# A change to a kernel

A Trainium2 kernel in raw Bass. Each change is traced through the code before it is run; then its result is given, and at the end why.

## The inputs

From the reference program:

~~~python
kernel_name = 'mk_prb_d1_jaxref_r4_77c3dc'
_drawn_inputs = setup_inputs
def setup_inputs(seed: int=0):
    np.random.seed(seed)
    _w = jnp.asarray
    def _L0_attn_setup():
        import jax, jax.numpy as jnp
        import numpy as np
        B, S, DIN, DIM = (1, 1024, 256, 256)
        NH, NKV = (16, 4)
        HD = DIM // NH
        GS = NH // NKV
        key = jax.random.key(seed)
        ks = jax.random.split(key, 5)
        def w(k, shape, fan_in):
            return jax.random.normal(k, shape, jnp.float32) * fan_in ** (-0.5)
        return {'x': jax.random.normal(ks[0], (B, S, DIN), jnp.float32), 'wq': w(ks[1], (DIM, DIN), DIN), 'wk': w(ks[2], (NKV * HD, DIN), DIN), 'wv': w(ks[3], (NKV * HD, DIN), DIN), 'wo': w(ks[4], (DIM, DIM), DIM)}
    _L0_attn_in = _L0_attn_setup()
    def _L0_ffn_setup():
        import jax, jax.numpy as jnp
        import numpy as np
        B, N, D = (4, 1024, 256)
        E, S, F = (16, 64, 512)
        DO = 256
        EPS = 1e-05
        def _layernorm(x, g, b):
            mu = jnp.mean(x, axis=-1, keepdims=True)
            var = jnp.mean(jnp.square(x - mu), axis=-1, keepdims=True)
            return (x - mu) * jax.lax.rsqrt(var + EPS) * g + b
        key = jax.random.key(seed)
        ks = jax.random.split(key, 8)
        d = {'x': jax.random.normal(ks[0], (B, N, D), dtype=jnp.float32), 'norm_g': jnp.ones((D,), jnp.float32), 'norm_b': jnp.zeros((D,), jnp.float32), 'slot_g': jnp.ones((D,), jnp.float32), 'slot_b': jnp.zeros((D,), jnp.float32), 'scale': jnp.ones((1,), jnp.float32), 'slot_embeds': jax.random.normal(ks[1], (E, S, D), jnp.float32) / np.sqrt(D), 'Wg': jax.random.normal(ks[2], (E, D, F), jnp.float32) * np.sqrt(2.0 / (D + F)), 'bg': jnp.zeros((E, F), jnp.float32), 'Wu': jax.random.normal(ks[3], (E, D, F), jnp.float32) * np.sqrt(2.0 / (D + F)), 'bu': jnp.zeros((E, F), jnp.float32), 'Wd': jax.random.normal(ks[4], (E, F, DO), jnp.float32) * np.sqrt(2.0 / (F + DO)), 'bd': jnp.zeros((E, DO), jnp.float32)}
        return d
    _L0_ffn_in = _L0_ffn_setup()
    _d = {'L0_attn_x': _L0_attn_in['x'], 'L0_attn_wq': _L0_attn_in['wq'], 'L0_attn_wk': _L0_attn_in['wk'], 'L0_attn_wv': _L0_attn_in['wv'], 'L0_attn_wo': _L0_attn_in['wo'], 'L0_ffn_norm_g': _L0_ffn_in['norm_g'], 'L0_ffn_norm_b': _L0_ffn_in['norm_b'], 'L0_ffn_slot_g': _L0_ffn_in['slot_g'], 'L0_ffn_slot_b': _L0_ffn_in['slot_b'], 'L0_ffn_scale': _L0_ffn_in['scale'], 'L0_ffn_slot_embeds': _L0_ffn_in['slot_embeds'], 'L0_ffn_Wg': _L0_ffn_in['Wg'], 'L0_ffn_bg': _L0_ffn_in['bg'], 'L0_ffn_Wu': _L0_ffn_in['Wu'], 'L0_ffn_bu': _L0_ffn_in['bu'], 'L0_ffn_Wd': _L0_ffn_in['Wd'], 'L0_ffn_bd': _L0_ffn_in['bd']}
    _x0 = _d['L0_attn_x']
    _d['L0_attn_x'] = jax.random.normal(jax.random.fold_in(jax.random.key(seed), 1), (4, 2048, 256), dtype=_x0.dtype)
    del _x0
    return _d
def setup_inputs(seed=0):
    import zlib
    import numpy as np
    out = dict(_drawn_inputs(seed))
    spreads = {'L0_ffn_norm_g': (1.0, 0.2),
     'L0_ffn_norm_b': (0.0, 0.1),
     'L0_ffn_slot_g': (1.0, 0.2),
     'L0_ffn_slot_b': (0.0, 0.1),
     'L0_ffn_bg': (0.0, 0.1),
     'L0_ffn_bu': (0.0, 0.1),
     'L0_ffn_bd': (0.0, 0.1)}
    factors = {}
    for name, (base, spread) in spreads.items():
        noise = np.random.default_rng([zlib.crc32(name.encode()), seed]).standard_normal(out[name].shape)
        drawn = base * np.exp(spread * noise) if base else spread * noise
        out[name] = jnp.asarray(drawn.astype(out[name].dtype))
    for name, factor in factors.items():
        out[name] = (out[name] * factor).astype(out[name].dtype)
    return out
~~~

## The kernel

This version passes the check below. Parts that the changes do not touch are left out, as marked.

~~~python
from contextlib import ExitStack
import concourse.bass as bass
from concourse import mybir
ALU = mybir.AluOpType
ACT = mybir.ActivationFunctionType
AX = mybir.AxisListType
F32 = mybir.dt.float32
BF16 = mybir.dt.bfloat16
F32R = mybir.dt.float32r
RMAX = bass.bass_isa.ReduceOp.max
P = 128
B, S, D = 4, 2048, 256
NH, NKV, HD = 16, 4, 16
GS = NH // NKV
E, SL, F = 16, 64, 512
NS = E * SL
DK = D // P
EPS = 1e-5
LOW = -3.0e38
TOK = B * S
CH = 512
TPC = CH // P
CPB = S // CH
NCH = TOK // CH
TPB = S // P
SB = NS // P
Q_PART = (0, 0, 1)
K_PART = (0, 1, 0)
KR = HD * len(Q_PART)
RG = 64
NRG = P // RG
HL = GS // NRG
VW = 32
class Alloc:
    def __init__(self, nc, ctx, tag):
        self.nc, self.ctx, self.tag = nc, ctx, tag
    def sb(self, name, shape, dt=F32):
        return self.ctx.enter_context(self.nc.sbuf_tensor(f"{self.tag}_{name}", shape, dt))
    def ps(self, name, shape, dt=F32):
        return self.ctx.enter_context(self.nc.psum_tensor(f"{self.tag}_{name}", shape, dt))
    def sem(self, name):
        return self.ctx.enter_context(self.nc.semaphore(f"{self.tag}_{name}"))
def wait_apart(eng, sem, value, passed):
    eng.wait_ge(sem, value)
    eng.sem_inc(passed, 1)
def prepare(nc, w, io):
    with ExitStack() as ctx:
# ... lines 48 to 56 left out
        loaded, zeroed, made = a.sem("loaded"), a.sem("zeroed"), a.sem("made")
# ... lines 58 to 60 left out
        NLOAD = 13
# ... lines 62 to 77 left out
        with nc.Block() as block:
# ... lines 79 to 96 left out
            @block.gpsimd
            def _(pool):
                nc.gpsimd.memset(w["power"][:], -0.5).then_inc(zeroed, 1)
                nc.gpsimd.memset(ident[:], 0.0).then_inc(zeroed, 1)
                pool.wait_ge(zeroed, 2)
                nc.gpsimd.affine_select(out=ident[:], in_=ident[:], compare_op=ALU.not_equal, fill=1.0, base=0,
                                        pattern=[[-1, P]], channel_multiplier=1).then_inc(made, 1)
                nc.gpsimd.memset(w["causal"][:], 0.0).then_inc(zeroed, 1)
                nc.gpsimd.memset(w["ones"][:].bitcast(F32), 1.0).then_inc(zeroed, 1)
                pool.wait_ge(zeroed, 4)
                tri = w["causal"][:, CH - P:CH]
                nc.gpsimd.affine_select(out=tri, in_=tri, compare_op=ALU.is_ge, fill=LOW, base=0,
                                        pattern=[[-1, P]], channel_multiplier=1).then_inc(made, 1)
                pool.wait_ge(step, 2 * SB)
                nc.gpsimd.tensor_scalar(rs[:], mv[:, :, 1], EPS, None, ALU.add).then_inc(made, 1)
                pool.wait_ge(made, 3)
                nc.gpsimd.tensor_tensor(rs[:], rs[:], w["power"][:], ALU.pow).then_inc(rooted, 1)
            @block.vector
            def _(dve):
                n = 0
                def after(ins):
                    nonlocal n
                    ins.then_inc(step, 1)
                    n += 1
# ... lines 121 to 160 left out
            def _(pe):
                pe.wait_ge(made, 2)
                pe.wait_ge(loaded, 16 * (NLOAD + 1))
                for i, (parts, dest, _) in enumerate(jobs):
                    if i == 6:
                        pe.wait_ge(scaled, SB)
                    if i >= 8:
                        pe.wait_ge(kept, i - 7)
                    for src, rows, col in parts:
                        last = nc.tensor.transpose(bank[:, i % 8, col:col + rows], src, ident[0:rows, 0:rows])
                    last.then_inc(turned, 1)
def project(nc, w, io, scr):
    with ExitStack() as ctx:
# ... lines 174 to 188 left out
        sem = a.sem
# ... lines 190 to 198 left out
        NOUT = 6
        LAST = NCH - 1
# ... lines 201 to 204 left out
        def steps(step, eng):
            step(0, 0, 0)
            step(1, 0, 1)
            with eng.Fori(1, NCH // 2 - 2) as j:
                for q in range(2):
                    step(2 * j + q, j, q)
            for i in range(NCH - 4, NCH):
                step(i, i // 2, i % 2)
        known = lambda i: isinstance(i, int)
        with nc.Block() as block:
# ... lines 215 to 220 left out
                def chunk(i, j, q):
                    sp.wait_ge(y_ready, i * TPC + TPC)
                    sp.dma_start(scr["y"][i], y[:, q]).then_inc(out[q], 16)
                    wait_apart(sp, low_ready, 3 * i + 6, passed)
                    for m in range(2):
                        sp.dma_start(scr["q_out"][i, m], part[:, q, m].bitcast(F32)).then_inc(out[q], 16)
                    sp.dma_start(scr["k_out"][i], part[64:128, q, 2].bitcast(F32)).then_inc(out[q], 16)
                    sp.wait_ge(yT_kept, DK * i + 2 * DK)
                    sp.dma_start(scr["yT_out"][i], yT[:, q]).then_inc(out[q], 16)
                    sp.wait_ge(v_ready, i + 2)
                    sp.dma_start(scr["v_out"][i], v[:, q].rearrange("p g t c -> p (g t c)")).then_inc(out[q], 16)
# ... lines 232 to 254 left out
                def norm(r, i, j, q):
                    src, dst, ready = ((x, xn, xn_ready), (xn, y, y_ready))[r]
                    dve.wait_ge(st_done[r], i * 2 * TPC + 2 * TPC)
                    dve.wait_ge(rs_ready[r], i + 1)
                    if r == 1:
                        dve.wait_ge(out[q], 16 * NOUT * j + 16 * NOUT)
                    elif not known(i) or i >= 2:
                        dve.wait_ge(y_ready, TPC * (i - 1))
                        dve.wait_ge(xT_ready, DK * (i - 1))
                    for t in range(TPC):
                        nc.vector.tensor_scalar(dst[:, q, t], src[:, q, t], mv[:, r, q, t, 0:1],
                                                rs[:, r, q, t:t + 1], ALU.subtract, ALU.mult).then_inc(ready, 1)
                def splits(i, q):
                    for s in range(3):
                        dve.wait_ge(high_ready, 3 * i + s + 1)
                        r = rows(s)
                        nc.vector.tensor_tensor(part[r, q, s, 1, :], pj[r, s, :], part[r, q, s, 0, :].bitcast(F32),
                                                ALU.subtract).then_inc(low_ready, 1)
                def step(i, j, q):
                    if not known(i) or i + 2 <= LAST:
                        stats(0, i + 2, j + 1, q)
                    if not known(i) or i + 1 <= LAST:
                        norm(0, i + 1, j + q, 1 - q)
                        stats(1, i + 1, j + q, 1 - q)
                    splits(i, q)
                    if not known(i) or i + 1 <= LAST:
                        norm(1, i + 1, j + q, 1 - q)
# ... lines 282 to 287 left out
            @block.gpsimd
            def _(pool):
                def roots(r, i, q):
                    wait_apart(pool, st_done[r], i * 2 * TPC + 2 * TPC, passed)
                    nc.gpsimd.tensor_scalar(rs[:, r, q], mv[:, r, q, :, 1], EPS, None, ALU.add).then_inc(eps_added[r], 1)
                    pool.wait_ge(eps_added[r], i + 1)
                    nc.gpsimd.tensor_tensor(rs[:, r, q], rs[:, r, q], w["power"][:, 0:TPC],
                                            ALU.pow).then_inc(rs_ready[r], 1)
                def step(i, j, q):
                    if not known(i) or i + 2 <= LAST:
                        roots(0, i + 2, q)
                    if not known(i) or i + 1 <= LAST:
                        roots(1, i + 1, 1 - q)
# ... lines 301 to 305 left out
            def _(act):
                act.wait_ge(v_ones, 1)
                def x_turned(i, j, q):
                    if not known(i) or i >= 2:
                        act.wait_ge(pj_ready, 3 * (i - 1))
                    for k in range(DK):
                        act.wait_ge(xT_ready, DK * i + k + 1)
                        nc.scalar.copy(xT[:, q, k, :], xTp[:, k, :]).then_inc(xT_kept, 1)
                    if not known(i) or i + 2 <= LAST:
                        act.wait_ge(xn_ready, i * TPC + 3 * TPC)
                        act.dma_start(x[:, q], io["x"][i + 2]).then_inc(x_in[q], 16)
                def values(i, q):
                    act.wait_ge(vp_ready, i + 2)
                    nc.scalar.copy(v[:, q, :, :, 0:HD],
                                   vp[:, :, 0:64].rearrange("p t (g d) -> p g t d", g=NKV)).then_inc(v_ready, 1)
                def step(i, j, q):
                    if not known(i) or i >= 1:
# ... lines 323 to 342 left out
            def _(pe):
                def turn_x(i, q):
                    pe.wait_ge(xn_ready, i * TPC + 3 * TPC)
                    for k in range(DK):
                        pe.wait_ge(xT_kept, DK * i + k + 1)
                        for t in range(TPC):
                            last = nc.tensor.transpose(xTp[:, k, t * P:(t + 1) * P], xn[:, q, t, k * P:(k + 1) * P],
                                                       idn[:])
                        last.then_inc(xT_ready, 1)
                def turn_y(i, q):
                    pe.wait_ge(y_ready, i * TPC + TPC)
                    for k in range(DK):
                        pe.wait_ge(yT_kept, DK * i + k + 1)
                        for t in range(TPC):
                            last = nc.tensor.transpose(yTp[:, k, t * P:(t + 1) * P], y[:, q, t, k * P:(k + 1) * P],
                                                       idn[:])
                        last.then_inc(yT_ready, 1)
                def products(i, q):
                    pe.wait_ge(xT_kept, DK * i + 2 * DK)
                    for s in range(3):
                        pe.wait_ge(low_ready, 3 * i + s + 1)
                        for k in range(DK):
                            lhsT = w["wqT"][:, k, s * P:(s + 1) * P] if s < 2 else w["wkvT"][:, k, :]
                            last = nc.tensor.matmul(pj[:, s, :], lhsT, xT[:, q, k, :], start=(k == 0),
                                                    stop=(k == DK - 1))
                        last.then_inc(pj_ready, 1)
                def turn_v(i):
                    pe.wait_ge(v_ready, i + 1)
                    wait_apart(pe, vT_ready, i + 1, passed)
                    for t in range(TPC):
                        last = nc.tensor.transpose(vp[:, t, 0:64], vT[:, t * P:(t + 1) * P], idn[0:64, 0:64])
                    last.then_inc(vp_ready, 1)
                def step(i, j, q):
                    if not known(i) or i >= 1:
                        turn_v(i - 1)
                    products(i, q)
                    if not known(i) or i + 1 <= LAST:
                        turn_x(i + 1, 1 - q)
                    turn_y(i, q)
                turn_x(0, 0)
                steps(step, pe)
                turn_v(LAST)
def attend(nc, w, scr):
    def chunk_units(c):
        full = [(c, kb) for kb in range(TPC * c)]
        diag = [(c, TPC * c + i) for i in range(TPC)]
        if c == 0:
            return [diag[i] for i in (0, 3, 1, 2)]
        n = len(full) + TPC
        at = [(2 * i + 1) * n // (2 * TPC) for i in range(TPC)]
        rest = iter(full)
        return [diag[at.index(k)] if k in at else next(rest) for k in range(n)]
    UNITS = [u for c in range(CPB) for u in chunk_units(c)]
    NU = len(UNITS)
    NBG = B * NKV
    STEPS = NBG * NU
    MAXES = [(c, h, t, j) for c in range(CPB) for t in range(TPC) for j in range(c + 1) for h in (1, 0, 3, 2)]
    NM = len(MAXES)
    MPS = NM // NU
    NBANK = 7
    LEAD = 20
    AV_LAG = 2
    C_LAG = 4
    ROWS = GS * TPC
    NPR = 4
    first = [u for u in range(NU) if u == 0 or UNITS[u - 1][0] != UNITS[u][0]]
    final = [u for u in range(NU) if u == NU - 1 or UNITS[u + 1][0] != UNITS[u][0]]
    on_diag = [u for u, (c, kb) in enumerate(UNITS) if kb >= TPC * c]
    last_max = [max(n for n, x in enumerate(MAXES) if x[0] == c) + 1 for c in range(CPB)]
    ALL_STEPS = range(-LEAD, STEPS + C_LAG + 1)
    def unit(n):
        c, kb = UNITS[n % NU]
        return n // NU, c, kb, max(0, kb - TPC * c) * P
    def maxes_of(s):
        lo = MPS * (s + LEAD)
        return [k for k in range(lo, lo + MPS) if k < NBG * NM]
    def m_events(s):
        lo, hi = MPS * (s + LEAD), MPS * (s + LEAD + 1)
        return [(bg, c) for bg in range(NBG) for c in range(CPB) if lo < bg * NM + last_max[c] <= hi]
    def c_events(s, lag):
        n = s - lag
        return [(n // NU, UNITS[n % NU][0])] if 0 <= n < STEPS and n % NU in final else []
    def program(s):
        xs = [("x", k) for k in maxes_of(s)]
        ev = [("m",) + e for e in m_events(s - 1)] + [("c",) + e for e in c_events(s, C_LAG)]
        if not 0 <= s < STEPS:
            st = [None] * GS
        else:
            st = [("s", s, h) for h in range(GS)]
        av = [("a", s - AV_LAG)] if 0 <= s - AV_LAG < STEPS else []
        xs = xs + [None] * (MPS - len(xs))
        out = [st[0], xs[0], st[1], xs[1]] + ev + [xs[2], st[2], st[3], xs[3]] + av
        return [e for e in out if e]
    fills = [e for s in ALL_STEPS for e in program(s) if e[0] != "a"]
    bank_of = {e: n % NBANK for n, e in enumerate(fills)}
    before = {e: fills[n - NBANK] for n, e in enumerate(fills) if n >= NBANK}
    turn = {e: n for n, e in enumerate(e for e in fills if e[0] != "s")}
    with ExitStack() as ctx:
        a = Alloc(nc, ctx, "att")
        passed = a.sem("passed")
        qs = a.sb("qs", [P, NKV, CPB, HL * CH], F32R)
        ks = a.sb("ks", [P, NKV, S], F32R)
        v = a.sb("v", [P, NKV, TPB, VW])
        pr = a.sb("pr", [P, NPR, GS, CH])
        junk = a.sb("junk", [P, 2, CH], BF16)
        mx = a.sb("mx", [P, 2, ROWS, CPB])
        nm = a.sb("nm", [P, ROWS])
        nml = a.sb("nml", [P, NRG, 2, HL * TPC], F32R)
        mrow = a.sb("mrow", [2 * ROWS, CPB, P], F32R)
        cT = a.sb("cT", [P, 2, CH])
        rz = a.sb("rz", [P, TPC, GS])
        cn = a.sb("cn", [P, CPB, TPC, GS * HD])
        ring = a.ps("ring", [P, NBANK, CH])
        acc = a.ps("acc", [P, CH])
        sem = a.sem
        loaded = [sem(f"loaded{g}") for g in range(NKV)]
        zeroed = [sem(f"zeroed{g}") for g in range(NKV)]
        m_rows = [sem(f"m_rows{c}") for c in range(CPB)]
        c_out = [sem(f"c_out{c}") for c in range(CPB)]
        (ones_set, sT_ready, exp_done, mask_done, pv_done, mb_ready, mb_used, m_step, nm_ready,
         cT_ready, rz_ready) = (
            sem(n) for n in ("ones_set", "sT_ready", "exp_done", "mask_done", "pv_done", "mb_ready",
                             "mb_used", "m_step", "nm_ready", "cT_ready", "rz_ready"))
        NLD = NRG * (len(Q_PART) + len(K_PART)) + 1
        def wait_bank(pe, e):
            if e in before:
                kind = before[e][0]
                if kind == "s":
                    _, n, h = before[e]
                    pe.wait_ge(exp_done, GS * n + h + 1)
                else:
                    pe.wait_ge(mb_used, turn[before[e]] + 1)
        with nc.Block() as block:
            @block.sync
            def _(sp):
                def load(b, g):
                    for j in range(len(Q_PART)):
                        for rg in range(NRG):
                            r = slice(RG * rg + HD * j, RG * rg + HD * (j + 1))
                            if b == 0 and HD * j >= 32:
                                sp.wait_ge(zeroed[g], 2 * NRG)
                            sp.dma_start(qs[r, g].bitcast(F32), scr["q_in"][b, Q_PART[j], g, rg]).then_inc(loaded[g], 16)
                            sp.dma_start(ks[r, g].bitcast(F32), scr["k_in"][b, K_PART[j], g]).then_inc(loaded[g], 16)
                    sp.dma_start(v[:, g].rearrange("p (c t) w -> p c (t w)", c=CPB),
                                 scr["v_in"][b, :, g]).then_inc(loaded[g], 16)
                for g in range(NKV):
                    load(0, g)
                    for rg in range(NRG):
                        for hl in range(2):
                            row = RG * rg + KR + hl
                            sp.dma_start(ks[row:row + 1, g, :].bitcast(F32),
                                         w["ones"][0:S // 64, :].bitcast(F32)).then_inc(ones_set, 16)
                for s in ALL_STEPS:
                    for e in program(s):
                        if e[0] == "m":
                            _, bg, c = e
                            sp.wait_ge(mb_used, turn[e] + 1)
                            for rg in range(NRG):
                                row = RG * rg + KR
                                sp.dma_start(qs[row:row + 2, bg % NKV, c, :].bitcast(F32),
                                             mrow[rg * ROWS:(rg + 1) * ROWS, c, :].bitcast(F32)).then_inc(m_rows[c], 16)
                        elif e[0] == "c":
                            _, bg, c = e
                            g = bg % NKV
                            sp.wait_ge(mb_used, turn[e] + 1)
                            sp.dma_start(scr["ctx_out"][bg // NKV, c, :, :, g * GS * HD:(g + 1) * GS * HD],
                                         cn[:, c]).then_inc(c_out[c], 16)
                    bg = (s - AV_LAG) // NU
                    if s >= NU and (s - AV_LAG) % NU == 0 and bg + NKV - 1 < NBG:
                        sp.wait_ge(pv_done, bg * NU)
                        load((bg - 1) // NKV + 1, (bg - 1) % NKV)
                for c in range(CPB):
                    sp.wait_ge(c_out[c], 16 * NBG)
            @block.gpsimd
            def _(pool):
                for g in range(1, NKV):
                    for rg in range(NRG):
                        r = slice(RG * rg + 32, RG * (rg + 1))
                        nc.gpsimd.memset(qs[r, g].bitcast(F32), 0.0).then_inc(zeroed[g], 1)
                        nc.gpsimd.memset(ks[r, g].bitcast(F32), 0.0).then_inc(zeroed[g], 1)
                for n in range(STEPS):
                    if n % NU in on_diag:
                        bg, c, kb, off = unit(n)
                        wait_apart(pool, exp_done, GS * n + GS, passed)
                        blk = pr[:, n % NPR, :, off:off + P]
                        nc.gpsimd.affine_select(out=blk, in_=blk, compare_op=ALU.is_ge, fill=0.0, base=0,
                                                pattern=[[0, GS], [1, P]],
                                                channel_multiplier=-1).then_inc(mask_done, 1)
            @block.scalar
            def _(act):
                for s in ALL_STEPS:
                    if 0 <= s < STEPS:
                        bg, c, kb, off = unit(s)
                        if s >= NPR:
                            act.wait_ge(pv_done, s - NPR + 1)
                        for h in range(GS):
                            act.wait_ge(sT_ready, GS * s + h + 1)
                            nc.scalar.activation(pr[:, s % NPR, h, off:CH], ring[:, bank_of["s", s, h], off:CH],
                                                 ACT.Exp, scale=float(HD) ** -0.5).then_inc(exp_done, 1)
                    for bg, c in c_events(s, AV_LAG):
                        m = bg * CPB + c
                        act.wait_ge(pv_done, s - AV_LAG + 1)
                        if m >= 2:
                            act.wait_ge(rz_ready, m - 1)
                        nc.scalar.copy(cT[:, c % 2, :], acc[:, :]).then_inc(cT_ready, 1)
            @block.vector
            def _(dve):
                for rg in range(NRG):
                    r = slice(RG * rg + 32, RG * (rg + 1))
                    nc.vector.memset(qs[r, 0].bitcast(F32), 0.0).then_inc(zeroed[0], 1)
                    nc.vector.memset(ks[r, 0].bitcast(F32), 0.0).then_inc(zeroed[0], 1)
                for s in ALL_STEPS:
                    for e in program(s):
# ... lines 556 to 558 left out
                        if e[0] == "x":
                            c, h, t, j = MAXES[e[1] % NM]
                            r = (h % NRG * HL + h // NRG) * TPC + t
                            dst = mx[:, c % 2, r, j:j + 1]
                            if j < c:
                                dve.wait_ge(mb_ready, n + 1)
                                nc.vector.tensor_reduce(dst, ring[:, bank, :], AX.X, ALU.max).then_inc(mb_used, 1)
                            else:
                                wd = (t + 1) * P
                                if n >= 2:
                                    dve.wait_ge(mb_used, n - 1)
                                wait_apart(dve, mb_ready, n + 1, passed)
                                nc.vector.tensor_tensor_reduce(junk[:, h % 2, 0:wd], ring[:, bank, 0:wd],
                                                               w["causal"][:, CH - wd:CH], 1.0, LOW, ALU.add, ALU.max,
                                                               dst).then_inc(mb_used, 1)
                        elif e[0] == "m":
                            _, bg, c = e
                            dve.wait_ge(mb_ready, n + 1)
                            if bg >= 1:
                                dve.wait_ge(m_rows[c], 16 * NRG * bg)
                            nc.vector.tensor_copy(mrow[:, c, :], ring[0:2 * ROWS, bank, 0:P]).then_inc(mb_used, 1)
                        else:
                            _, bg, c = e
                            ct = ring[:, bank, :].rearrange("p (t h w) -> p t h w", t=TPC, h=GS)
                            dve.wait_ge(mb_ready, n + 1)
                            dve.wait_ge(mb_used, n)
                            nc.vector.reciprocal(rz[:, :, :], ct[:, :, :, HD]).then_inc(rz_ready, 1)
                            dve.wait_ge(rz_ready, bg * CPB + c + 1)
                            if bg >= 1:
                                dve.wait_ge(c_out[c], 16 * bg)
                            nc.vector.tensor_tensor(cn[:, c].rearrange("p t (h d) -> p t h d", h=GS),
                                                    ct[:, :, :, 0:HD],
                                                    rz[:, :, :].unsqueeze(3).to_broadcast([P, TPC, GS, HD]),
                                                    ALU.mult).then_inc(mb_used, 1)
                    for bg, c in m_events(s):
                        m = bg * CPB + c
                        dve.wait_ge(mb_used, turn["x", maxes_of(s)[-1]] + 1)
                        nc.vector.tensor_reduce(nm[:], mx[:, c % 2, :, 0:c + 1], AX.X, ALU.max,
                                                negate=True).then_inc(m_step, 1)
                        dve.wait_ge(m_step, 2 * m + 1)
                        by_group = nm[:].rearrange("p (r x) -> p r x", r=NRG)
                        nc.vector.tensor_copy(nml[:, :, 0, :], by_group).then_inc(m_step, 1)
                        dve.wait_ge(m_step, 2 * m + 2)
                        nc.vector.tensor_tensor(nml[:, :, 1, :], by_group, nml[:, :, 0, :].bitcast(F32),
                                                ALU.subtract).then_inc(nm_ready, 1)
            @block.tensor
            def _(pe):
                for s in ALL_STEPS:
                    for e in program(s):
                        if e[0] == "s":
                            _, n, h = e
                            bg, c, kb, off = unit(n)
                            g, rg, hf = bg % NKV, h % NRG, h // NRG
                            if h == 0 and n % NU in first:
                                if n < NBG:
                                    pe.wait_ge(ones_set, 16 * 2 * NRG * NKV)
                                pe.wait_ge(m_rows[c], 16 * NRG * (bg + 1))
                            wait_bank(pe, e)
                            r = slice(RG * rg, RG * (rg + 1))
                            nc.tensor.matmul(ring[:, bank_of[e], off:CH], ks[r, g, kb * P:(kb + 1) * P],
                                             qs[r, g, c, hf * CH + off:(hf + 1) * CH],
                                             start=True, stop=True).then_inc(sT_ready, 1)
                        elif e[0] == "x":
                            k = e[1]
                            bg, (c, h, t, j) = k // NM, MAXES[k % NM]
                            g = bg % NKV
                            if k % NM == 0:
                                pe.wait_ge(loaded[g], 16 * NLD * (bg // NKV + 1))
                            wait_bank(pe, e)
                            r = slice(RG * (h % NRG), RG * (h % NRG) + KR)
                            q0 = h // NRG * CH + t * P
                            wd = CH if j < c else (t + 1) * P
                            nc.tensor.matmul(ring[:, bank_of[e], 0:wd], qs[r, g, c, q0:q0 + P],
                                             ks[r, g, j * CH:j * CH + wd], start=True, stop=True).then_inc(mb_ready, 1)
                        elif e[0] == "m":
                            _, bg, c = e
                            wait_bank(pe, e)
                            pe.wait_ge(nm_ready, bg * CPB + c + 1)
                            nc.tensor.transpose(ring[0:2 * ROWS, bank_of[e], 0:P],
                                                nml[:].rearrange("p r a x -> p (r a x)").bitcast(F32),
                                                w["ident"][:]).then_inc(mb_ready, 1)
                        elif e[0] == "c":
                            _, bg, c = e
                            wait_bank(pe, e)
                            pe.wait_ge(cT_ready, bg * CPB + c + 1)
                            for t in range(TPC):
                                last = nc.tensor.transpose(ring[:, bank_of[e], t * P:(t + 1) * P],
                                                           cT[:, c % 2, t * P:(t + 1) * P], w["ident"][:])
                            last.then_inc(mb_ready, 1)
                        else:
                            n = e[1]
                            bg, c, kb, off = unit(n)
                            pe.wait_ge(exp_done, GS * n + GS)
                            if n % NU in on_diag:
                                pe.wait_ge(mask_done, bg * len(on_diag) + on_diag.index(n % NU) + 1)
                            if n % NU in first and bg + c > 0:
                                pe.wait_ge(cT_ready, bg * CPB + c)
                            for h in range(GS):
                                last = nc.tensor.matmul(acc[VW * h:VW * (h + 1), off:CH], v[:, bg % NKV, kb, :],
                                                        pr[:, n % NPR, h, off:CH], start=(n % NU in first),
                                                        stop=(n % NU in final), skip_group_check=True)
                            last.then_inc(pv_done, 1)
def dispatch(nc, w, scr):
    HB = SB // 2
    with ExitStack() as ctx:
        a = Alloc(nc, ctx, "dis")
        passed = a.sem("passed")
        yT = a.sb("yT", [P, 2, DK, CH])
        yTh, yTl = a.sb("yTh", [P, CPB, DK, CH], F32R), a.sb("yTl", [P, CPB, DK, CH], F32R)
        y = a.sb("y", [P, TPB, D + 2])
        lg = a.sb("lg", [P, TPB, NS])
# ... lines 670 to 679 left out
        sem = a.sem
# ... lines 681 to 684 left out
        (ones_set, lp_ready, lg_ready, nr_ready, cm_done, ca_ready, e1_ready, d_ready, rz_ready, sl_ready, slT_ready, slT_kept) = (
            sem(n) for n in ("ones_set", "lp_ready", "lg_ready", "nr_ready", "cm_done", "ca_ready", "e1_ready",
                             "d_ready", "rz_ready", "sl_ready", "slT_ready",
                             "slT_kept"))
# ... lines 689 to 694 left out
        with nc.Block() as block:
            @block.sync
            def _(sp):
                for s, n in credits:
                    sp.sem_inc(s, n)
                def slots_out(b):
                    for s in range(SB):
                        sp.wait_ge(slT_kept, DK * (b * SB + SB + s + 1))
                        for k in range(DK):
                            sp.dma_start(scr["slot_out"][b, s, k],
                                         slT[:, s % HB, k, :].rearrange("p (e j) -> p e j", e=2)).then_inc(s_out, 16)
                def load_y(b, c, first):
                    if not first:
                        sp.wait_ge(d_free, 2 * TPB * (b - 1) + TPB + TPC * c + TPC + 1)
                    sp.dma_start(y[:, TPC * c:TPC * (c + 1), 0:D], scr["y_in"][b, c]).then_inc(y_in[c], 16)
                def batch(b, first):
                    for c in range(CPB):
                        if not (first and c < 2):
                            sp.wait_ge(yT_split, b * CPB + c - 1)
                        sp.dma_start(yT[:, c % 2], scr["yT_in"][b, c]).then_inc(yT_in[c], 16)
                    for c in range(CPB):
# ... lines 716 to 731 left out
            def _(act):
                with act.Fori(0, B) as b:
# ... lines 734 to 747 left out
                    for n in range(2 * TPB):
                        hf, t = divmod(n, TPB)
                        act.wait_ge(sub_v if t % 2 else sub_p, (b + 1) * TPB + hf * (TPB // 2) + t // 2 + 1)
                        cols = lg[:, t, hf * 512:(hf + 1) * 512]
                        nc.scalar.activation(cols, cols, ACT.Exp).then_inc(d_ready, 1)
# ... lines 753 to 763 left out
            def _(dve):
                nc.vector.memset(y[:, :, D:D + 2], 1.0).then_inc(ones_set, 1)
                def less_max(b, hf, t):
                    h = slice(hf * 512, (hf + 1) * 512)
                    dve.wait_ge(ca_ready, 2 * b + hf + 3)
                    dve.wait_ge(e1_ready, b * TPB + t + 1)
                    nc.vector.tensor_tensor(lg[:, t, h], lg[:, t, h], ca[:, h], ALU.subtract).then_inc(sub_v, 1)
                def slots(b, hf):
                    for s in range(hf * HB, (hf + 1) * HB):
                        if s < HB:
                            dve.wait_ge(d_free, 2 * TPB * b + TPB + 1)
                        else:
                            dve.wait_ge(d_free, 2 * TPB * b + 2 * TPB + 1)
                        nc.vector.reciprocal(rz[:, s:s + 1], bank(s)[:, D:D + 1]).then_inc(rz_ready, 1)
                        dve.wait_ge(rz_ready, b * SB + s + 1)
                        if s >= HB:
                            dve.wait_ge(slT_ready, b * SB + s - HB + 1)
                        nc.vector.tensor_scalar(sl[:, s % HB, :], bank(s)[:, 0:D], rz[:, s:s + 1], None,
                                                ALU.mult).then_inc(sl_ready, 1)
# ... lines 783 to 799 left out
            @block.gpsimd
            def _(pool):
                with pool.Fori(0, B) as b:
                    pool.wait_ge(lg_ready, b * TPB + 2)
                    for c in range(CPB):
                        wait_apart(pool, yT_in[c], 16 * b + 16, passed)
                        nc.gpsimd.tensor_copy(yTh[:, c], yT[:, c % 2]).then_inc(yT_high, 1)
                        pool.wait_ge(yT_high, b * CPB + c + 1)
                        nc.gpsimd.tensor_tensor(yTl[:, c], yT[:, c % 2], yTh[:, c].bitcast(F32),
                                                ALU.subtract).then_inc(yT_split, 1)
                    pool.wait_ge(sub_v, (b + 1) * TPB)
                    for hf in range(2):
                        h = slice(hf * 512, (hf + 1) * 512)
                        pool.wait_ge(sub_p, (b + 1) * TPB + hf * (TPB // 2))
                        wait_apart(pool, cm_done, b * TPB + TPB, passed)
                        nc.gpsimd.partition_all_reduce(ca[:, h], cm[:, h], P, RMAX).then_inc(ca_ready, 1)
                        pool.wait_ge(ca_ready, 2 * b + hf + 3)
                        for t in range(0, TPB, 2):
                            pool.wait_ge(e1_ready, b * TPB + t + 1)
                            nc.gpsimd.tensor_tensor(lg[:, t, h], lg[:, t, h], ca[:, h],
                                                    ALU.subtract).then_inc(sub_p, 1)
            @block.tensor
            def _(pe):
                pe.wait_ge(ones_set, 1)
                with pe.Fori(0, B) as b:
                    pe.wait_ge(slT_kept, DK * (b * SB + HB))
                    for t in range(TPB):
                        if t % TPC == 0:
                            pe.wait_ge(yT_split, b * CPB + t // TPC + 1)
                        pe.wait_ge(lg_ready, b * TPB + t + 1)
                        for h in range(2):
# ... lines 831 to 842 left out
                    def turn(hf):
                        for s in range(hf * HB, (hf + 1) * HB):
                            pe.wait_ge(sl_ready, b * SB + s + 1)
                            for k in range(DK):
                                last = nc.tensor.transpose(bank(s)[:, k * P:(k + 1) * P], sl[:, s % HB, k * P:(k + 1) * P],
                                                           w["ident"][:])
                            last.then_inc(slT_ready, 1)
# ... lines 850 to 860 left out
def experts(nc, w, io, scr):
    FB = F // P
    RB = B * SL // P
    NB = 4
    NGU, NDN = 3, 2
# ... lines 866 to 877 left out
        sem = a.sem
# ... lines 879 to 886 left out
                def load_gu(e):
                    q = e % NB
                    if e >= NB:
                        sp.wait_ge(gu_ready, 2 * (e - NB) + 2)
                    for dst, src in ((sl[:, q], scr["slot_in"][e]), (wg[:, q], io["Wg"][e]), (wu[:, q], io["Wu"][e])):
                        sp.dma_start(dst, src).then_inc(gu_in[q], 16)
                def load_down(e):
                    q = e % NB
                    if e >= NB:
                        sp.wait_ge(o_ready, e - NB + 1)
                        sp.wait_ge(eo_ready, RB * (e - NB + 1))
                    for dst, src in ((wd[:, q], io["Wd"][e]), (bd[:, q], io["bd"][e].partition_broadcast(P))):
                        sp.dma_start(dst, src).then_inc(down_in[q], 16)
                def store(e):
                    sp.wait_ge(eo_ready, RB * (e + 1))
                    for b in range(B):
                        r = slice(SL * (b % 2), SL * (b % 2) + SL)
                        sp.dma_start(scr["eo_out"][e, b], eo[r, e % 2, b // 2, :]).then_inc(out[e % 2], 16)
# ... lines 905 to 916 left out
            def _(act):
                for e in range(E):
                    for f in range(FB):
                        act.wait_ge(gu_ready, 2 * e + f // 2 + 1)
                        if e >= 2:
                            act.wait_ge(h_ready, FB * (e - 2) + f + 1)
                        nc.scalar.activation(gate[:, e % 2, f, :], gp[:, f, :], ACT.Gelu,
                                             bias=w["bgT"][:, f, e:e + 1]).then_inc(gate_ready, 1)
            @block.vector
            def _(dve):
                def hidden(e):
                    if e >= 2:
                        dve.wait_ge(o_ready, e - 1)
                    for f in range(FB):
                        dve.wait_ge(gate_ready, FB * e + f + 1)
                        nc.vector.scalar_tensor_tensor(out=h[:, e % 2, f, :], in0=up[:, f, :],
                                                       scalar=w["buT"][:, f, e:e + 1], in1=gate[:, e % 2, f, :],
                                                       op0=ALU.add, op1=ALU.mult).then_inc(h_ready, 1)
                def output(e):
                    dve.wait_ge(o_ready, e + 1)
                    dve.wait_ge(down_in[e % NB], 16 * NDN * (e // NB + 1))
                    if e >= 2:
                        dve.wait_ge(out[e % 2], 16 * B * (e // 2))
                    for r in range(RB):
                        nc.vector.tensor_tensor(eo[:, e % 2, r, :], op[:, e % 2, r, :], bd[:, e % NB, :],
                                                ALU.add).then_inc(eo_ready, 1)
# ... lines 943 to 949 left out
                def gate_up(e):
                    q = e % NB
                    pe.wait_ge(gu_in[q], 16 * NGU * (e // NB + 1))
                    for half in range(FB // 2):
                        if e >= 1:
                            pe.wait_ge(h_ready, FB * (e - 1) + 2 * half + 2)
                        for f in (2 * half, 2 * half + 1):
                            for dst, wt in ((gp, wg), (up, wu)):
                                for k in range(DK):
                                    last = nc.tensor.matmul(dst[:, f, :], wt[:, q, k, f * P:(f + 1) * P], sl[:, q, k, :],
                                                            start=(k == 0), stop=(k == DK - 1))
                        last.then_inc(gu_ready, 1)
                def down(e):
                    pe.wait_ge(down_in[e % NB], 16 * NDN * (e // NB + 1))
                    pe.wait_ge(h_ready, FB * e + FB)
                    if e >= 2:
                        pe.wait_ge(eo_ready, RB * (e - 1))
                    for r in range(RB):
                        for f in range(FB):
                            last = nc.tensor.matmul(op[:, e % 2, r, :], h[:, e % 2, f, r * P:(r + 1) * P],
                                                    wd[:, e % NB, f, :], start=(f == 0), stop=(f == FB - 1))
                    last.then_inc(o_ready, 1)
# ... lines 972 to 976 left out
def combine(nc, w, io, scr):
    NB = 4
    with ExitStack() as ctx:
# ... lines 980 to 993 left out
        sem = a.sem
# ... lines 995 to 1005 left out
        with nc.Block() as block:
# ... lines 1007 to 1024 left out
                def store(b, t):
                    act.wait_ge(o_ready, b * TPB + t + 1 + NB)
                    act.dma_start(io["out_tile"][b, t], o[:, t % 2]).then_inc(out[t % 2], 16)
# ... lines 1028 to 1081 left out
            @block.gpsimd
            def _(pool):
                nc.gpsimd.tensor_copy(woh[:], w["woT"][:]).then_inc(wo_high, 1)
                pool.wait_ge(wo_high, 1)
                nc.gpsimd.tensor_tensor(wol[:], w["woT"][:], woh[:].bitcast(F32), ALU.subtract).then_inc(wo_split, 1)
                for b in range(B):
                    pool.wait_ge(eo_in[b], 16)
                    nc.gpsimd.tensor_copy(eoh[:, b], eo[:, b]).then_inc(eo_high, 1)
                    pool.wait_ge(eo_high, b + 1)
                    nc.gpsimd.tensor_tensor(eol[:, b], eo[:, b], eoh[:, b].bitcast(F32),
                                            ALU.subtract).then_inc(eo_split, 1)
# ... lines 1093 to 1129 left out
def block_kernel(nc, x, wq, wk, wv, wo, norm_g, norm_b, slot_g, slot_b, scale, slot_embeds,
                 Wg, bg, Wu, bu, Wd, bd, out):
    def dram(name, shape, dt=F32):
        return nc.dram_tensor(name, shape, dt, kind="Internal").ap()
# ... lines 1134 to 1176 left out
            "ones": a.sb("ones", [P, NKV * S // P], F32R), "power": a.sb("power", [P, SB]), "gbT": a.sb("gbT", [P, 2 * DK]),
# ... lines 1178 to 1184 left out
_INS = ['L0_attn_x', 'L0_attn_wq', 'L0_attn_wk', 'L0_attn_wv', 'L0_attn_wo', 'L0_ffn_norm_g', 'L0_ffn_norm_b',
        'L0_ffn_slot_g', 'L0_ffn_slot_b', 'L0_ffn_scale', 'L0_ffn_slot_embeds', 'L0_ffn_Wg', 'L0_ffn_bg',
        'L0_ffn_Wu', 'L0_ffn_bu', 'L0_ffn_Wd', 'L0_ffn_bd']
_OUTS = [((B, S, D), 'float32')]
def kernel(**inputs):
# ... lines 1190 to 1195 left out
    for name in _INS:
        a = _np.ascontiguousarray(inputs[name])
        arrays[f"in_{name}_dram"] = a
        args.append(nc.dram_tensor(f"in_{name}_dram", a.shape, _mybir.dt.from_np(a.dtype), kind="ExternalInput").ap())
    for i, (shape, dtype) in enumerate(_OUTS):
        dt = _mybir.dt.from_np(_np.dtype(dtype))
        args.append(nc.dram_tensor(f"out_{i}_dram", shape, dt, kind="ExternalOutput").ap())
# ... lines 1203 to 1207 left out
~~~

## The check

Each version is built for the chip and then run in the instruction-level simulator with its race detector on. The run must end, and the outputs must be finite and agree with the reference within bounds. A version can fail by a data race, a semaphore race, a deadlock, NaN or inf, wrong values, a read of memory that it has not written, or a refusal by the build. The simulator fills memory that was never written with NaN and refuses most reads of bytes that still belong to an earlier tile.

## Change 1, to the kernel above

~~~diff
--- before.py
+++ after.py
@@ -396,7 +396,17 @@
     NU = len(UNITS)
     NBG = B * NKV
     STEPS = NBG * NU
-    MAXES = [(c, h, t, j) for c in range(CPB) for t in range(TPC) for j in range(c + 1) for h in (1, 0, 3, 2)]
+    def chunk_maxes(c, rg):
+        heads = [h for h in range(GS) if h % NRG == rg]
+        full = [(c, h, t, j) for t in range(TPC) for h in heads for j in range(c)]
+        diag = [(c, h, t, c) for t in (3, 0, 2, 1) for h in heads]
+        if rg == 0:
+            diag = diag[len(diag) // 2:] + diag[:len(diag) // 2]
+        n = len(full) + len(diag)
+        at = {(2 * i + 1) * n // (2 * len(diag)) for i in range(len(diag))}
+        full, diag = iter(full), iter(diag)
+        return [next(diag) if k in at else next(full) for k in range(n)]
+    MAXES = [x for c in range(CPB) for pair in zip(chunk_maxes(c, 1), chunk_maxes(c, 0)) for x in pair]
     NM = len(MAXES)
     MPS = NM // NU
     NBANK = 7
@@ -405,6 +415,7 @@
     C_LAG = 4
     ROWS = GS * TPC
     NPR = 4
+    FIRST_LOADS = {0: 1, 20: 2, 60: 3}
     first = [u for u in range(NU) if u == 0 or UNITS[u - 1][0] != UNITS[u][0]]
     final = [u for u in range(NU) if u == NU - 1 or UNITS[u + 1][0] != UNITS[u][0]]
     on_diag = [u for u, (c, kb) in enumerate(UNITS) if kb >= TPC * c]
@@ -459,9 +470,10 @@
         zeroed = [sem(f"zeroed{g}") for g in range(NKV)]
         m_rows = [sem(f"m_rows{c}") for c in range(CPB)]
         c_out = [sem(f"c_out{c}") for c in range(CPB)]
-        (ones_set, sT_ready, exp_done, mask_done, pv_done, mb_ready, mb_used, m_step, nm_ready,
+        ones_set = [sem(f"ones_set{g}") for g in range(NKV)]
+        (sT_ready, exp_done, mask_done, pv_done, mb_ready, mb_used, m_step, nm_ready,
          cT_ready, rz_ready) = (
-            sem(n) for n in ("ones_set", "sT_ready", "exp_done", "mask_done", "pv_done", "mb_ready",
+            sem(n) for n in ("sT_ready", "exp_done", "mask_done", "pv_done", "mb_ready",
                              "mb_used", "m_step", "nm_ready", "cT_ready", "rz_ready"))
         NLD = NRG * (len(Q_PART) + len(K_PART)) + 1
         def wait_bank(pe, e):
@@ -485,14 +497,17 @@
                             sp.dma_start(ks[r, g].bitcast(F32), scr["k_in"][b, K_PART[j], g]).then_inc(loaded[g], 16)
                     sp.dma_start(v[:, g].rearrange("p (c t) w -> p c (t w)", c=CPB),
                                  scr["v_in"][b, :, g]).then_inc(loaded[g], 16)
-                for g in range(NKV):
+                def load_first(g):
                     load(0, g)
                     for rg in range(NRG):
                         for hl in range(2):
                             row = RG * rg + KR + hl
                             sp.dma_start(ks[row:row + 1, g, :].bitcast(F32),
-                                         w["ones"][0:S // 64, :].bitcast(F32)).then_inc(ones_set, 16)
+                                         w["ones"][0:S // 64, :].bitcast(F32)).then_inc(ones_set[g], 16)
+                load_first(0)
                 for s in ALL_STEPS:
+                    if s in FIRST_LOADS:
+                        load_first(FIRST_LOADS[s])
                     for e in program(s):
                         if e[0] == "m":
                             _, bg, c = e
@@ -520,6 +535,8 @@
                         r = slice(RG * rg + 32, RG * (rg + 1))
                         nc.gpsimd.memset(qs[r, g].bitcast(F32), 0.0).then_inc(zeroed[g], 1)
                         nc.gpsimd.memset(ks[r, g].bitcast(F32), 0.0).then_inc(zeroed[g], 1)
+                for g in range(1, NKV):
+                    pool.wait_ge(zeroed[g], 2 * NRG)
                 for n in range(STEPS):
                     if n % NU in on_diag:
                         bg, c, kb, off = unit(n)
@@ -610,8 +627,8 @@
                             bg, c, kb, off = unit(n)
                             g, rg, hf = bg % NKV, h % NRG, h // NRG
                             if h == 0 and n % NU in first:
-                                if n < NBG:
-                                    pe.wait_ge(ones_set, 16 * 2 * NRG * NKV)
+                                if bg < NKV and c == 0:
+                                    pe.wait_ge(ones_set[g], 16 * 2 * NRG)
                                 pe.wait_ge(m_rows[c], 16 * NRG * (bg + 1))
                             wait_bank(pe, e)
                             r = slice(RG * rg, RG * (rg + 1))
~~~

### Trace

1. The diff, hunk by hunk.
   - `MAXES` is rebuilt by `chunk_maxes(c, rg)`. This changes the order of the x fills, and so which (h, t, j) meets which `ring` bank.
   - `FIRST_LOADS = {0: 1, 20: 2, 60: 3}` is added.
   - `ones_set` becomes four semaphores, and the name tuple loses one entry on each side.
   - On sync, `load_first(g)` runs for g=0 up front and for g=1, 2, 3 at steps 0, 20, 60. It touches `qs`, `ks`, `v`, `loaded[g]`, `ones_set[g]`.
   - gpsimd waits for `zeroed[g]` at 4 for g=1..3, after its memsets.
   - The tensor engine waits for `ones_set[g]` at 64 when `bg < NKV and c == 0`.

2. Is `MAXES` still complete? For each rg, `heads` has two entries, so `full` has 4*2*c = 8c and `diag` has 8, giving n = 8(c+1). The positions are (2i+1)(c+1)//2 for i=0..7.
   - c=0: 0..7.
   - c=1: 1,3,..,15.
   - c=2: 1,4,7,10,13,16,19,22.
   - c=3: 2,6,..,30.

   Each set has eight distinct values below n, so neither iterator runs out. The rotation for rg 0 turns t order 3,0,2,1 into 2,1,3,0 with nothing lost. The total is 16+32+48+64 = 160 = `NM`. `NU` = 4+8+12+16 = 40, so `MPS` = 4 as before. Every (c,h,t,j) occurs once.

3. Do the m events still follow their inputs? Chunks remain in order, so `last_max` is 16, 48, 96, 160, all multiples of 4. `m_events(s)` for (0,0) needs 4(s+21)=16, so s=-17, and `maxes_of(-17)` is 12..15, all of chunk 0. The reduce then waits `dve.wait_ge(mb_used, turn["x", maxes_of(s)[-1]] + 1)`, which covers all sixteen columns. For c=3 the last is k=159 at s=19. Columns `0:c+1` of all 16 rows are written, since r = (h%2*2 + h//2)*4+t takes all values 0..15. The input to `nm` is complete.

4. Can `mx` be overwritten before its reduce? Chunk c+2 writes the same half. Its writes come after the vector engine has passed `dve.wait_ge(m_step, 2 * m + 1)` for chunk c. Across batches, chunk 2 is reduced before the next bg's chunk 0 writes. That wait closes it.

5. `junk[:, h % 2, 0:wd]` has only two halves, and its guard is `dve.wait_ge(mb_used, n - 1)`, which proves turns 0..n-2 done but not turn n-1. Could turn n-1 use the same half now that diagonals are spread? The zip puts rg 1 first and rg 0 second: h%2 runs 1,0,1,0 over every position. `NM` is even, so the alternation continues from k=159 (h even) to k=160 (h odd). An m or c event between two x turns only widens the gap. In chunk 1, positions 0,1 are full and positions 2,3 are diagonal, again odd h then even h. Two writes of one half are at least two turns apart, so the guard suffices.

6. Ring banks: `fills` keeps the same kinds in the same places, because each step still has four x's. `bank_of` is n % 7, and `wait_bank` waits for the consumer of the fill seven earlier through `mb_used` or `exp_done`. A full matmul fills 512 columns, one bank, and the reduce reads `ring[:, bank, :]`. A diagonal writes `0:wd` and is read over `0:wd` only. Row tiles differ between neighbouring x's, but consecutive fills hit different banks, and the Trainium skill's PSUM page faults different row tiles only when they meet in one bank. A bank is reused only after its reader finished, which itself followed the earlier matmul. No collision arises.

7. Do the delayed loads come before use? x of bg starts at k=160*bg, at step 40*bg-20: 20, 60, 100 for bg 1, 2, 3. sync issues them at 0, 20, 60, before that step's events. `pe.wait_ge(loaded[g], 16 * NLD * (bg // NKV + 1))` is 208 for bg<4, with NLD = 13 = 12 row DMAs plus v. Thirteen increments of 16 meet it exactly.

8. Can sync be stuck before issuing? To reach s=0 it passes only m events of bg 0, e.g. (0,0) at step -16, whose inputs need `loaded[0]` alone. To reach s=20 it needs events before step 20. To reach s=60 it also passes s=42, where `sp.wait_ge(pv_done, 40)` needs pv of unit 39, issued by the tensor engine at s=41. The tensor engine by then needs `loaded[1]` (issued at 0), and at 60 it needs `loaded[2]` (issued at 20). Context stores up to there depend on earlier fills. There is no cycle.

9. Could a later load overtake a first one on the same group? b=1 loads occur at s=42, 82, 122, 162 for g=0..3, each after that group's first load (start, 0, 20, 60). The one at 82 waits `pv_done` 80, so bg 1's 208 was already consumed. The increments toward 416 cannot satisfy the wait for 208 early.

10. Memsets against DMAs: rows 32..63 of each row group are zeroed. In `load(0, g)` j=2 waits `zeroed[g]` at 4 before writing rows 32..47, and the ones DMAs follow on rows 48, 49. Vector memsets supply four increments for g=0, and gpsimd supplies four for each other g. The `qs` rows 48, 49 get `mrow` first at step 24 for bg 1, 64 for bg 2, 104 for bg 3, each after sync has passed that wait. Hence no zeroing can land over a maximum.

11. Ones: 2 rg * 2 hl = 4 DMAs, 64 in all, equal to `16 * 2 * NRG`. The x matmul reads only `KR` = 48 rows, never rows 48 and above. The first s matmul of bg reads all 64 and has c == 0, because `UNITS` starts with chunk 0. At n=0, 40, 80, 120 the condition is true with g=0..3. Does dropping the old wait at n=4 matter? No: the wait at n=0 already demanded the full count. Later batches keep those rows, since reloads cover rows 0..47.

12. The gpsimd wait needs only its own four increments per g, issued already, so it ends. The semaphore list comes to about 31 of the 256 on the core, of which some are reserved, and the 10-name tuple matches the 10 strings. Partly omitted vector lines set `n` and `bank`; they are unchanged.

13. Weighing: counts, order and coverage close. The riskiest access is the spread diagonal's write to `junk`, closed by the strict h parity from the zip together with `dve.wait_ge(mb_used, n - 1)`. Next is the late ones DMA, closed by `pe.wait_ge(ones_set[g], 16 * 2 * NRG)`. The forecast is that the version will pass.

Verdict before the run: it passes the check (chance of passing: 92 in 100).

### Result

The version passed the check. It also gave the right result on a Trainium2 chip.

## Why change 1 passed

A near version failed with a semaphore race:

~~~text
SemaphoreRace: PE (I-17121) waits for semaphore $151 att_ones_set >= 64, which can be met by SP (I-1550) (incremented it to 16), SP (I-1551) (incremented it to 32), SP (I-1552) (incremented it to 48), SP (I-1553) (incremented it to 64) and also by SP (I-1575) (incremented it to 80), SP (I-1576) (incremented it to 96), SP (I-1577) (incremented it to 112), SP (I-1578) (incremented it to 128): on hardware the wait may pass after either.
~~~

From that version to this one (the hunks that bear on the fault; 2 others are left out):

~~~diff
--- before.py
+++ after.py
@@ -470,7 +471,8 @@
         m_rows = [sem(f"m_rows{c}") for c in range(CPB)]
         c_out = [sem(f"c_out{c}") for c in range(CPB)]
-        (ones_set, sT_ready, exp_done, mask_done, pv_done, mb_ready, mb_used, m_step, nm_ready,
+        ones_set = [sem(f"ones_set{g}") for g in range(NKV)]
+        (sT_ready, exp_done, mask_done, pv_done, mb_ready, mb_used, m_step, nm_ready,
          cT_ready, rz_ready) = (
-            sem(n) for n in ("ones_set", "sT_ready", "exp_done", "mask_done", "pv_done", "mb_ready",
+            sem(n) for n in ("sT_ready", "exp_done", "mask_done", "pv_done", "mb_ready",
                              "mb_used", "m_step", "nm_ready", "cT_ready", "rz_ready"))
         NLD = NRG * (len(Q_PART) + len(K_PART)) + 1
@@ -502,9 +504,9 @@
                             row = RG * rg + KR + hl
                             sp.dma_start(ks[row:row + 1, g, :].bitcast(F32),
-                                         w["ones"][0:S // 64, :].bitcast(F32)).then_inc(ones_set, 16)
+                                         w["ones"][0:S // 64, :].bitcast(F32)).then_inc(ones_set[g], 16)
                 load_first(0)
                 for s in ALL_STEPS:
-                    if s >= 0 and s % NU == (0 if s < NU else NU // 2) and s // NU + 1 < NKV:
-                        load_first(s // NU + 1)
+                    if s in FIRST_LOADS:
+                        load_first(FIRST_LOADS[s])
                     for e in program(s):
                         if e[0] == "m":
@@ -624,6 +628,6 @@
                             g, rg, hf = bg % NKV, h % NRG, h // NRG
                             if h == 0 and n % NU in first:
-                                if n < NBG:
-                                    pe.wait_ge(ones_set, 16 * 2 * NRG * (g + 1))
+                                if bg < NKV and c == 0:
+                                    pe.wait_ge(ones_set[g], 16 * 2 * NRG)
                                 pe.wait_ge(m_rows[c], 16 * NRG * (bg + 1))
                             wait_bank(pe, e)
~~~

The fragile place is the late load of the ones rows (48 and 49 of each 64-row group of `ks`). The first "s" matmul of each group reads them, while sync is already loading later groups.

Here `.then_inc(ones_set[g], 16)` runs 2 * 2 = 4 times per group, and only in `load_first(g)`. `pe.wait_ge(ones_set[g], 16 * 2 * NRG)` therefore asks for 64 of 64, and no other increment can stand in. The condition `bg < NKV and c == 0` places it at units 0, 40, 80 and 120.

The near version had one `ones_set`. PE waited for 64, and the message names both possible sources: I-1550 to I-1553 (16 to 64) and I-1575 to I-1578 (80 to 128). By the code these are groups 0 and 1: sync called `load_first(1)` at step 0, and nothing made it wait until PE had passed its wait for 64 or until group 0's four increments had landed.

The deciding rule is in the message: a wait must not be satisfiable by different increments. The Trainium skill's DMA page supports it for the chip, because DMAs in flight on one semaphore can fill each other's count.

By the code, the near version's `if n < NBG` also limited the wait to bg 0, so groups 1 to 3 had no ones wait at all. No run shows that second gap.

The trace in hindsight. The forecast was right. Step 11 decided it, counting four ones DMAs per group, 64 in all, against a wait for exactly 64, and placing the waits at n=0, 40, 80, 120. Step 11 is incomplete: it mentions the old wait at n=4 only, while `n < NBG` with `first` gave n=0, 4 and 12; its closing reason covers all three. Step 13 ranks `junk` above the ones load, though the near version's failure was in the ones load. The pass agrees with steps 5, 8 and 9 on `junk`, sync progress and `loaded[g]`. The remark on left-out vector lines rests on `n` and `bank` being set there, outside the diff.

To carry over. When up-front DMA loads are moved into a running loop, check for every wait on a shared semaphore whether a later group's increments are ordered after neither the wait nor the increments that it counts, and whether each group's first reader still has a wait. One semaphore per group, waited at its full count, closes both here.
